# A change to a kernel

A Trainium2 kernel in raw Bass. Each change is traced through the code before it is run; then its result is given, and at the end why.

## The inputs

From the reference program:

~~~python
kernel_name = 'mk_xattn_seq_d4_seqx_r8_71b4a1'
~~~

The reference program's inputs, by name, type and shape:

~~~text
x: float32 [8, 256, 128]
ctx_512: float32 [8, 64, 64]
mask_BxSxS_ik0: int32 [8, 256, 256]
mask_Bx1xS2_if1: int32 [8, 1, 64]
L0_xattn_Wq: float32 [128, 128]
L0_xattn_Wk: float32 [128, 64]
L0_xattn_Wv: float32 [128, 64]
L0_xattn_Wo: float32 [128, 128]
L0_xattn_gate_w1: float32 [64, 192]
L0_xattn_gate_b1: float32 [64]
L0_xattn_gate_w2: float32 [1, 64]
L0_xattn_gate_b2: float32 [1]
L0_xattn_ent_w: float32 [1, 128]
L0_xattn_ent_b: float32 [1]
L0_xattn_ln_scale: float32 [128]
L0_xattn_ln_bias: float32 [128]
L0_xattn_mem_pos_embed: float32 [1, 64, 128]
L1_xattn_Wq: float32 [128, 128]
L1_xattn_bq: float32 [128]
L1_xattn_Wk: float32 [64, 128]
L1_xattn_bk: float32 [128]
L1_xattn_Wv: float32 [64, 128]
L1_xattn_bv: float32 [128]
L1_xattn_Wo: float32 [128, 128]
L1_xattn_bo: float32 [128]
L2_xattn_norm_g: float32 [128]
L2_xattn_norm_b: float32 [128]
L2_xattn_sa_kv: float32 [6, 128, 2048]
L2_xattn_sa_q: float32 [6, 128, 1024]
L2_xattn_sa_ow: float32 [6, 1024, 128]
L2_xattn_sa_ob: float32 [6, 128]
L2_xattn_ca_kv: float32 [6, 64, 2048]
L2_xattn_ca_q: float32 [6, 128, 1024]
L2_xattn_ca_ow: float32 [6, 1024, 128]
L2_xattn_ca_ob: float32 [6, 128]
L2_xattn_ff_w1: float32 [6, 128, 512]
L2_xattn_ff_b1: float32 [6, 512]
L2_xattn_ff_w2: float32 [6, 512, 128]
L2_xattn_ff_b2: float32 [6, 128]
L2_xattn_pre_g: float32 [6, 128]
L2_xattn_pre_b: float32 [6, 128]
L3_xattn_Wq: float32 [128, 128]
L3_xattn_bq: float32 [128]
L3_xattn_Wk: float32 [64, 128]
L3_xattn_bk: float32 [128]
L3_xattn_Wv: float32 [64, 128]
L3_xattn_bv: float32 [128]
L3_xattn_gamma: float32 [128]
L3_xattn_beta: float32 [128]
~~~

## The kernel

This version passes the check below. Parts that the changes do not touch are left out, as marked.

~~~python
from contextlib import ExitStack
import numpy as np
import concourse.bass as bass
from concourse import mybir
F32 = mybir.dt.float32
F32R = mybir.dt.float32r
BF16 = mybir.dt.bfloat16
I32 = mybir.dt.int32
ALU = mybir.AluOpType
ACT = mybir.ActivationFunctionType
AX = mybir.AxisListType
NB, SEQ, DM = 8, 256, 128
NCTX, DC = 64, 64
TOK = NB * SEQ
NT = TOK // 128
NLAYER, NH, HD, FF = 6, 16, 64, 512
NHP = NH // 2
CK = NB * NCTX
H0 = 16
NG, GT = 4, 4
GTOK = GT * 128
NEG = -float(2 ** 33)
BIG = 3.0e38
COLS = ["gate_b1", "gate_b2", "ent_b", "l1_bq", "l1_bk", "l1_bv", "l3_bq", "l3_bk", "norm_g", "norm_b"]
COL = {n: i for i, n in enumerate(COLS)}
PRE_G, PRE_B, FFB = len(COLS), len(COLS) + NLAYER, len(COLS) + 2 * NLAYER
NCOL = FFB + NLAYER * 4
ROWS = ["ln_scale", "ln_bias", "l1_bo"]
ROWS3 = ["l3_bv", "l3_gamma", "l3_beta"]
ROW = {n: i for r in (ROWS, ROWS3) for i, n in enumerate(r)}
# ... lines 31 to 34 left out
def offsets(parts):
    at, out = 0, {}
    for name, rows, n in parts:
# ... lines 38 to 40 left out
class Queues:
# ... lines 42 to 45 left out
    def put(self, engine, call, after=(), signal=True, by=1, sem=None):
        waits = []
        for s, v in flat(after):
            if v > self.waited[engine].get(s, 0):
                self.waited[engine][s] = v
                waits = [w for w in waits if w[0] != s] + [(s, v)]
        sem = sem or engine
        if signal:
            self.count[sem] = self.count.get(sem, 0) + by
        self.work[engine].append((waits, call, sem if signal else None, by))
        return (sem, self.count.get(sem, 0))
    def run(self, engine, handle, sems):
        for waits, call, sem, by in self.work[engine]:
# ... lines 59 to 61 left out
            if sem:
                ins.then_inc(sems[sem], by)
def flat(after):
    if isinstance(after, tuple) and len(after) == 2 and isinstance(after[0], str):
        return [after]
    out = []
    for a in after:
        out += flat(a)
    return out
class Ring:
    def __init__(self, views):
        self.views, self.at = views, 0
        self.freed, self.held = [[] for _ in views], [False] * len(views)
    def take(self):
        if all(self.held):
            raise ValueError("every buffer is held")
        while self.held[self.at]:
            self.at = (self.at + 1) % len(self.views)
        i = self.at
        self.held[i] = True
        self.at = (i + 1) % len(self.views)
        return i, self.views[i], self.freed[i]
    def free(self, i, after):
        self.freed[i], self.held[i] = flat(after), False
class Background:
    def __init__(self):
        self.chains = []
    def start(self, chain):
        self.chains.append(chain)
    def tick(self, times=1):
        for _ in range(times):
            for chain in list(self.chains):
                try:
# ... lines 95 to 100 stand in the diff
def decoder_kernel(nc, A, out):
    q = Queues(["pe", "act", "dve", "pool", "sp"])
    ctx = ExitStack()
    with ctx:
        def sb(name, shape, dt=F32):
            return ctx.enter_context(nc.sbuf_tensor(name, shape, dt))
        def mm(o, l, r, start=True, stop=True, after=(), signal=False):
            return q.put("pe", lambda e: e.matmul(o, l, r, start=start, stop=stop), after, signal)
        def mm3(o, l, r, after=(), signal=False, more=False):
            mm(o, l[0], r[0], True, False, after)
            mm(o, l[0], r[1], False, False)
            return mm(o, l[1], r[0], False, not more, (), signal)
        def tr(o, i, after=(), signal=False):
            return q.put("pe", lambda e: e.transpose(o, i, ident[:, :]), after, signal)
        def act(o, i, f=ACT.Copy, bias=0.0, scale=1.0, accum=None, after=()):
            if f == ACT.Copy:
                return q.put("act", lambda e: e.copy(o, i), after)
            if accum is None:
                return q.put("act", lambda e: e.activation(o, i, f, bias=bias, scale=scale), after)
            return q.put("act", lambda e: e.activation(o, i, f, bias=bias, scale=scale, accum_out=accum), after)
        def copy(eng, o, i, after=()):
            if eng == "act":
                return act(o, i, after=after)
            return q.put(eng, lambda e: e.tensor_copy(o, i), after)
        def tt(eng, o, a, b, op, after=()):
            return q.put(eng, lambda e: e.tensor_tensor(o, a, b, op), after)
        def ts(eng, o, a, s1, s2, op0, op1=None, after=()):
            if op1 is None:
                return q.put(eng, lambda e: e.tensor_scalar(o, a, s1, None, op0), after)
            return q.put(eng, lambda e: e.tensor_scalar(o, a, s1, s2, op0, op1), after)
        def stt(o, a, s, b, op0, op1, after=()):
            return q.put("dve", lambda e: e.scalar_tensor_tensor(out=o, in0=a, scalar=s, in1=b, op0=op0, op1=op1), after)
        def red(o, i, op, after=()):
            return q.put("dve", lambda e: e.tensor_reduce(o, i, AX.X, op), after)
        def recip(o, i, after=()):
            return q.put("dve", lambda e: e.reciprocal(o, i), after)
        def fill(eng, o, v, after=()):
            return q.put(eng, lambda e: e.memset(o, v), after)
        def load(o, i, group, after=()):
            return q.put("sp", lambda e: e.dma_start(o, i), after, by=16, sem="ld_" + group)
        def tables(after=()):
            q.put("act", lambda e: e.preload_act_table_set("natural_log_exp_and_others"), after, signal=False)
# ... lines 143 to 145 left out
        maskb = sb("maskb", [128, NT, SEQ], BF16)
        big_hi = sb("big_hi", [128, 8192], F32R)
        big_lo = sb("big_lo", [128, 8192], F32R)
        vals = sb("vals", [128, 8192])
        ag_hi = sb("ag_hi", [128, 2048], F32R)
        ag_lo = sb("ag_lo", [128, 2048], F32R)
        wv_hi = sb("wv_hi", [128, 1024], F32R)
        wv_lo = sb("wv_lo", [128, 1024], F32R)
        wo = sb("wo", [128, NHP, DM])
        stage = sb("stage", [128, 3072])
        uHH = sb("uHH", [128, CK + NCTX], F32R)
        uLL = sb("uLL", [128, CK + NCTX], F32R)
        mHH = sb("mHH", [128, CK], F32R)
        mLL = sb("mLL", [128, CK], F32R)
        work = sb("work", [128, 3, 1024])
        lnbuf = sb("lnbuf", [128, 2, 512])
        pt = sb("pt", [128, 2, 1024])
        ident = sb("ident", [128, 128])
        cols = sb("cols", [128, NCOL])
        rows = sb("rows", [128, len(ROWS), DM])
        lrows = sb("lrows", [128, 3, DM])
        rowscale = sb("rowscale", [128, NT])
        maskrow = sb("maskrow", [128, CK], BF16)
        ones = sb("ones", [128, 128], BF16)
        hmask = sb("hmask", [128, H0])
        st = sb("st", [128, 3, GT, 6])
        mv = sb("mv", [128, 3, GT, 2])
# ... lines 173 to 176 left out
        cmx = sb("cmx", [128, 4, 16])
        csum = sb("csum", [128, 4, 16])
        crec = sb("crec", [128, 4, 16])
        gate = sb("gate", [128, NT])
        rmask = sb("rmask", [128, NB])
        rinv = sb("rinv", [128, NB])
        psums = [ctx.enter_context(nc.psum_tensor(f"ps{i}", [128, 512], F32)) for i in range(8)]
        bank = Ring(psums)
        slot = Ring([work[:, i, :] for i in range(3)])
        lnslot = Ring([lnbuf[:, i, :] for i in range(2)])
        ptslot = Ring([pt[:, i, :] for i in range(2)])
        smslot = Ring(list(range(4)))
        csslot = Ring(list(range(4)))
        stslot = Ring(list(range(3)))
        vals_free = [[] for _ in range(4)]
        tn_free = [[] for _ in range(NG)]
        tn_ready = [None] * NG
        t_ready = [[] for _ in range(NT)]
        S = {}
        back = Background()
        def f(ap):
            return ap.bitcast(F32)
        def col(name):
            return cols[:, COL[name]:COL[name] + 1]
# ... lines 201 to 203 left out
        def split_sb(i, hi, lo, after, wr=()):
            a = act(hi, i, after=[after, wr])
            return [a, tt("pool", lo, i, f(hi), ALU.subtract, after=[a])]
        so, n_small = offsets(SMALL)
        so3, n_small3 = offsets(SMALL3)
        assert n_small <= 1536
        ctxT = stage[:, 2560:3072]
        wv_raw0 = stage[:, 1536:2560]
        def small(name, o=so):
            at, r, n = o[name]
            return stage[0:r, at:at + n]
        xT = vals[:, 0:TOK]
        kT0, v1 = vals[:, TOK:TOK + CK], vals[:, TOK + CK:TOK + 2 * CK]
        k1, vw = wo[:, 4:8, :], wo[:, 0:4, :]
        loaded_xT = load(xT, A["xT"], "xT")
# ... lines 219 to 221 left out
        loaded = load(hmask[:, :], A["hmask"], "in")
# ... lines 223 to 225 left out
        loaded_cols = load(cols[:, :], A["cols"], "cols")
        mi = lnbuf[:, 0, :].bitcast(I32)
        loaded_m2 = load(mi, A["mask2"].rearrange("(o k) -> o k", o=1).to_broadcast([128, CK]), "m2")
# ... lines 229 to 234 left out
        ones_set = fill("pool", ones[:, :], 1.0)
        entw = work[:, 0, 0:NB * NB].rearrange("p (b c) -> p b c", b=NB)
        entw_zero = fill("pool", entw, 0.0)
        mrow_zero = fill("pool", maskrow[:, :], 0.0)
        i, ps, freed = bank.take()
# ... lines 240 to 249 left out
        i, ps, freed = bank.take()
        for a in range(NB // 2):
            v1_read = mm(ps[:, DM * a:DM * a + DM], v1[:, 128 * a:128 * a + 128], small("wo1"), after=[freed, kv1_ready],
# ... lines 253 to 261 left out
        for b in range(NB):
            z2 = copy("dve", entw[:, b, b:b + 1], small("entw"), after=[entw_zero, loaded])
        i, ps, freed = bank.take()
        for b in range(NB):
            last = mm(ps[0:NB, 0:SEQ], entw[:, b, :], xT[:, SEQ * b:SEQ * b + SEQ], b == 0, b == NB - 1,
                      after=[freed, z2, loaded_xT], signal=(b == NB - 1))
        e_bank = i
        def entropy_gate(buf):
# ... lines 270 to 278 left out
            yield
            k = recip(e_s[:, 2:3], e_s[:, 1:2], after=[k])
            k = ts("dve", e_p, e_p, e_s[:, 2:3], None, ALU.mult, after=[k])
            k = ts("dve", e_l, e_p, 1e-9, None, ALU.add, after=[k])
            k = act(e_g, e_l, ACT.Ln, after=[k])
            yield
            k = tt("dve", e_g, e_g, e_p, ALU.mult, after=[k])
            k = red(e_s[:, 3:4], e_g, ALU.add, after=[k])
            k = ts("dve", e_s[:, 4:5], e_s[:, 3:4], -1.0, None, ALU.is_lt, after=[k])
            k = ts("dve", e_s[:, 8:16], ident[0:NB, 0:NB], e_s[:, 4:5], None, ALU.mult, after=[k, loaded_id])
            yield
            i, ps, freed = bank.take()
            k = mm(ps[:, 0:NB], e_1, e_s[:, 8:16], after=[freed, k, o8], signal=True)
# ... lines 292 to 297 stand in the diff
                       None, ALU.mult, after=[slot.freed[j], loaded])
                S["mh", c] = k
            return [S["mh", c] for c in range(len(heads))]
        def store_stack(ps, dst, m, after):
            a = act(dst, ps[:, :], after=[m, after])
            return tt("dve", dst[64:128, :], ps[64:128, :], f(dst[64:128, :]), ALU.subtract, after=[a])
        C_hi = big_hi[:, :].rearrange("p (b h k) -> p b h k", b=NB, h=NH)
        C_lo = big_lo[:, :].rearrange("p (b h k) -> p b h k", b=NB, h=NH)
# ... lines 306 to 311 stand in the diff
            j, WM, _ = slot.take()
            wm = masked_heads(j, WM, "wq0", range(8 * half, 8 * half + 8))
            for c in range(8):
                i, ps, freed = bank.take()
                m = mm(ps[:, :], WM[:, 128 * c:128 * c + 128], kT0, after=[freed, wm[c], kT0_ready], signal=True)
                k = split(ps[:, :].rearrange("p (b k) -> p b k", b=NB), C_hi[:, :, 8 * half + c, :],
# ... lines 318 to 325 stand in the diff
        for par in range(2):
            j, WM, _ = slot.take()
            wm = masked_heads(j, WM, "wo0T", range(par, 16, 2))
            for half in range(2):
                i, ps, freed = bank.take()
                for twice in range(2):
                    m = mm(ps[64 * twice:64 * twice + 64, :], small("wv0"), WM[:, 512 * half:512 * half + 512],
                           after=[freed, wm], signal=True)
                k = store_stack(ps, H_first[par][:, 512 * half:512 * half + 512], m, [])
                bank.free(i, k)
                h_ready.append(k)
            slot.free(j, m)
        back.tick()
        def self_weights(qT, kT, got, ag_free):
            ready = []
            for half in range(2):
                for par in range(2):
                    i, ps, freed = bank.take()
                    p = slice(64 * par, 64 * par + 64)
                    for c in range(4):
                        hp = 4 * half + c
                        m = mm(ps[:, 128 * c:128 * c + 128], kT[p, 128 * hp:128 * hp + 128], qT[p, 128 * hp:128 * hp + 128],
                               after=[freed, got], signal=(c == 3))
                    at = slice(1024 * half + 512 * par, 1024 * half + 512 * par + 512)
                    k = split(ps[:, :], ag_hi[:, at], ag_lo[:, at], [m, ag_free])
                    bank.free(i, k)
                    ready.append(k)
            S["A"] = ready
            return m
# ... lines 355 to 402 stand in the diff
                i, buf, freed = lnslot.take()
# ... lines 404 to 416 stand in the diff
                        i, ps, freed = bank.take()
                        r = H[par][:, 512 * half:512 * half + 512]
                        at = NCTX * ((b - par) % NB)
                        for n, part in enumerate((uHH, uLL)):
                            m = mm(ps[:, :], part[:, at:at + 2 * NCTX], r, n == 0, n == 1,
# ... lines 422 to 437 stand in the diff
                b = n // 2
                cs = slice(128 * n, 128 * n + 128)
                j, P, pfreed = slot.take()
                x, _, xfreed = csslot.take()
                subs = []
                for half in range(2):
                    i, ps, freed = bank.take()
                    hs = slice(8 * half, 8 * half + 8)
                    m = mm3(ps[:, :], (tn_hi[:, cs], tn_lo[:, cs]), (C_hi[:, b, hs, :], C_lo[:, b, hs, :]),
# ... lines 447 to 453 stand in the diff
                           cmx[:, x, hs].unsqueeze(2).to_broadcast([128, 8, NCTX]), ALU.subtract, after=[k, pfreed])
                    bank.free(i, k)
# ... lines 456 to 461 stand in the diff
                P3 = P.rearrange("p (h k) -> p h k", h=NH)
                k = red(csum[:, x, :], P3, ALU.add, after=[a])
                k = recip(crec[:, x, :], csum[:, x, :], after=[k])
                k = tt("pool", P3, P3, crec[:, x, :].unsqueeze(2).to_broadcast([128, NH, NCTX]), ALU.mult, after=[k])
                csslot.free(x, k)
                state[n] = [j, P, k]
            def turn(n):
                j, P, p_ready = state[n]
# ... lines 470 to 480 left out
            def output(n):
# ... lines 482 to 487 left out
                vals_free[n // GT] = [m]
                bank.free(i, finish(n, ps[:, 0:DM], m))
            for n in range(NT + 3):
                if 1 <= n <= NT:
                    normal(n - 1)
                if n < NT:
                    scores(n)
                back.tick()
                if n >= 3:
                    output(n - 3)
                    if (n - 3) % GT == GT - 1:
                        back.start(chain((n - 3) // GT))
# ... lines 500 to 505 stand in the diff
            for c, src in enumerate(srcs):
                k = q.put("dve", bn_call(st[:, x, c, :], src), [after[c], xfreed])
                if c == n // 2 - 1:
                    yield
            for c in range(n):
                k2 = q.put("dve", aggr_call(mv[:, x, c, :], st[:, x, c, :]), [k])
            v, y, w = ve[:, x, 0, 0:n], ve[:, x, 1, 0:n], ve[:, x, 2, 0:n]
            k = ts("dve", v, mv[:, x, 0:n, 1], eps, None, ALU.add, after=[k2])
            a = act(y, v, ACT.Ln, after=[k])
            a = act(y, y, ACT.Exp, scale=-0.5, after=[a])
            yield
            k = tt("dve", w, v, y, ALU.mult, after=[a])
            k = tt("dve", w, w, y, ALU.mult, after=[k])
            k = ts("dve", w, w, -0.5, 1.5, ALU.mult, ALU.add, after=[k])
            return x, tt("dve", mv[:, x, 0:n, 1], w, y, ALU.mult, after=[k])
        def load_bias(l, r, after):
            S["lrows", r] = load(lrows[:, r, :], A["lrows"][l, r:r + 1, :].to_broadcast([128, DM]), f"bias{r}", after)
        def layer_norm(g, gcol, bcol, l, r, keep=False):
            j, buf, jfreed = lnslot.take()
# ... lines 525 to 546 left out
            if keep:
                S["kept", g] = (j, buf, a)
            else:
                s = slice(GTOK * g, GTOK * g + GTOK)
                tn_ready[g] = split_sb(buf, tn_hi[:, s], tn_lo[:, s], a, tn_free[g])
                lnslot.free(j, tn_ready[g])
            yield
        norm = (col("norm_g"), col("norm_b"))
        def finish0(n, ps, m):
            if n % GT == 0:
                S["h"] = lnslot.take()
                S["h_done"] = []
# ... lines 559 to 565 stand in the diff
            return k
        def first_and_second(g):
            (j, buf, _), done = S["h_of", g]
            x, k = yield from statistics([buf[:, 128 * c:128 * c + 128] for c in range(GT)], 1e-5, [[k] for k in done])
            for c in range(GT):
                h = buf[:, 128 * c:128 * c + 128]
                kx = ts("dve", h, h, mv[:, x, c, 0:1], mv[:, x, c, 1:2], ALU.subtract, ALU.mult, after=[k])
            stslot.free(x, kx)
            h3 = buf.rearrange("p (n d) -> p n d", n=GT)
            k = tt("pool", h3, h3, rows[:, ROW["ln_scale"], :].unsqueeze(1).to_broadcast([128, GT, DM]), ALU.mult,
                   after=[kx, loaded_rows])
            k = tt("pool", h3, h3, rows[:, ROW["ln_bias"], :].unsqueeze(1).to_broadcast([128, GT, DM]), ALU.add, after=[k])
            yield
# ... lines 579 to 585 left out
            at = 2048 * g
            tT, q1 = vals[:, at:at + 512], vals[:, at + 512:at + 1024]
# ... lines 588 to 608 left out
            x, _, xfreed = csslot.take()
# ... lines 610 to 627 left out
            e = copy("act", tT, ps[:, :], after=[m])
            bank.free(i, e)
            yield
            i, ps, freed = bank.take()
            for c in range(GT):
                m = mm(ps[:, 128 * c:128 * c + 128], tT[:, 128 * c:128 * c + 128], vw[:, g, :],
                       after=[freed, e, vw_ready], signal=(c == GT - 1))
            vals_free[g] = [m]
            S["stage_read"] = m
            yield
            tv = t[:, GT * g:GT * g + GT, :]
            k = tt("dve", tv, ps[:, :].rearrange("p (n d) -> p n d", n=GT), tv, ALU.add, after=[m])
            bank.free(i, k)
# ... lines 641 to 651 stand in the diff
        V = vals[:, 0:4096].rearrange("p (n e) -> p n e", n=GT)
        oT = vals[:, 4096:8192].rearrange("p (b h k) -> p b h k", b=2, h=NHP)
        hT = vals[:, :].rearrange("p (g c k) -> p g c k", g=NG, c=4)
        w1, w2 = stage[:, 0:512], stage[:, 512:1024]
        def load_self(l, after):
            load(stage[:, 0:1024], A["wqT"][l], "self", after)
            load(stage[:, 1024:2048], A["wkT"][l], "self", after)
            return load(stage[:, 2048:3072], A["wv"][l], "self", after)
        def load_cross(l, after):
            load(stage[:, 0:1024], A["cqT"][l], "cross", after)
            load(stage[:, 1024:1536], A["ckT"][l], "cross", after)
            load(stage[:, 1536:2048], A["cvT"][l], "cross", after)
            return load(stage[:, 2048:3072], A["co"][l], "cross", after)
        def a_slice(h):
            hp, par = h // 2, h % 2
            at = 1024 * (hp // 4) + 512 * par + 128 * (hp % 4)
            return ag_hi[:, at:at + 128], ag_lo[:, at:at + 128]
        def w_project(g, hp, after):
            s = slice(GTOK * g, GTOK * g + GTOK)
            ready = []
# ... lines 672 to 692 left out
        def unit_scores(g, hp, b):
            j, P, pfreed = slot.take()
            x, _, xfreed = smslot.take()
            P4 = P.rearrange("p (a h k) -> p a h k", a=2, h=2)
            ex = []
            for a in range(2):
# ... lines 699 to 703 left out
                for h in range(2):
# ... lines 705 to 707 left out
                    ex.append(act(P4[:, a, h, :], P4[:, a, h, :], ACT.Exp, bias=nmx[:, x, c:c + 1], scale=-1.0,
                                  accum=den[:, x, c:c + 1], after=[k]))
# ... lines 710 to 765 left out
        def feed_forward(l, g):
# ... lines 767 to 776 left out
            lnslot.free(j, m)
            yield
            i, ps, freed = bank.take()
            for a in range(GT):
                for c in range(4):
                    m = mm(ps[:, 128 * a:128 * a + 128], hT[:, g, c, 128 * a:128 * a + 128], w2[:, 128 * c:128 * c + 128],
                           c == 0, c == 3, after=[freed, ev[c], S["w12"]], signal=(a == GT - 1 and c == 3))
            tv = t[:, GT * g:GT * g + GT, :]
            k = tt("dve", tv, ps[:, :].rearrange("p (n d) -> p n d", n=GT), tv, ALU.add,
                   after=[m, t_ready[GT * g:GT * g + GT]])
            bank.free(i, k)
            for n in range(GT * g, GT * g + GT):
# ... lines 789 to 804 stand in the diff
            v_free = [vals_free[0], vals_free[1]]
            w_project(0, 0, w_free[0])
            w_project(0, 1, w_free[1])
            scored, turned = {}, {}
# ... lines 809 to 824 stand in the diff
                    w_free[hp] = [S["scores_read"]]
                    S["tn_units", g] = S["scores_read"]
                    if g + 1 < NG:
                        w_project(g + 1, hp, w_free[hp])
                elif g == 0 and hp + 2 < NHP:
                    w_project(0, hp + 2, w_free[hp + 2])
# ... lines 831 to 833 left out
                if 2 <= s < 6 and g < NG:
                    v_project(g, 1, s - 2, [v_free, S["v_used", 1] if g else []])
                if 10 <= s < 14 and g + 1 < NG:
# ... lines 837 to 854 left out
            done = {}
            for what, lhs, rhs, dst in (("G", kT, qT, ag_hi), ("H", vT, co, ag_lo)):
                done[what] = []
                for par in range(2):
                    for half in range(2):
                        i, ps, freed = bank.take()
                        p = slice(64 * par, 64 * par + 64)
                        for c in range(4):
                            hp = 4 * half + c
                            for o in range(2):
                                m = mm(ps[64 * o:64 * o + 64, 128 * c:128 * c + 128], lhs[p, 64 * hp:64 * hp + 64],
                                       rhs[p, 128 * hp:128 * hp + 128], after=[freed, got_cross],
                                       signal=(c == 3 and o == 1))
                        at = slice(1024 * par + 512 * half, 1024 * par + 512 * half + 512)
                        k = store_stack(ps, dst[:, at], m, [S["A_read"]])
# ... lines 870 to 882 stand in the diff
                bank.free(i, k)
# ... lines 884 to 979 stand in the diff
        @block.tensor
        def _(e):
            q.run("pe", e, sems)
        @block.scalar
        def _(e):
            q.run("act", e, sems)
        @block.vector
        def _(e):
            q.run("dve", e, sems)
        @block.gpsimd
        def _(e):
            q.run("pool", e, sems)
        @block.sync
        def _(e):
            q.run("sp", e, sems)
# ... lines 995 to 1000 left out
def store_call(o, i):
    return lambda e: e.dma_start(o, i)
def layout(inputs):
# ... lines 1004 to 1006 left out
    def pack(parts, values):
        at, n = offsets(parts)
        a = np.zeros((128, n), np.float32)
        for name, rows, w in parts:
# ... lines 1011 to 1020 left out
    A = {
# ... lines 1022 to 1040 left out
    cols = np.zeros((128, NCOL), np.float32)
# ... lines 1042 to 1062 left out
~~~

## The check

Each version is built for the chip and then run in the instruction-level simulator with its race detector on. The run must end, and the outputs must be finite and agree with the reference within bounds. A version can fail by a data race, a semaphore race, a deadlock, NaN or inf, wrong values, a read of memory that it has not written, or a refusal by the build. The simulator fills memory that was never written with NaN and refuses most reads of bytes that still belong to an earlier tile.

## Change 1, to the kernel above

~~~diff
--- before.py
+++ after.py
@@ -95,6 +95,9 @@
                     next(chain)
                 except StopIteration:
                     self.chains.remove(chain)
+    def until(self, marks, mark):
+        while mark not in marks:
+            self.tick()
     def drain(self):
         while self.chains:
             self.tick()
@@ -292,6 +295,45 @@
             k = copy("dve", rmask[:, :], ps[:, 0:NB], after=[k])
             bank.free(i, k)
             S["rmask"] = ts("dve", rinv[:, :], rmask[:, :], -1.0, 1.0, ALU.mult, ALU.add, after=[k])
+        def output_gate(buf):
+            pooled, gbias = buf[0:64, 96:96 + NB], buf[0:64, 104:104 + NB]
+            k = red(pooled, ctxT[0:64, :].rearrange("c (b k) -> c b k", b=NB), ALU.add, after=[loaded])
+            k = ts("dve", pooled, pooled, 1.0 / NCTX, None, ALU.mult, after=[k])
+            i, ps, freed = bank.take()
+            k = mm(ps[0:64, 0:NB], small("g1p"), pooled, after=[freed, k], signal=True)
+            bias_set = ts("dve", gbias, ps[0:64, 0:NB], cols[0:64, COL["gate_b1"]:COL["gate_b1"] + 1], None, ALU.add,
+                          after=[k, loaded_cols])
+            bank.free(i, bias_set)
+            gi, gps, gfreed = bank.take()
+            silu = lnbuf[0:64, 1, :]
+            read = []
+            for g in range(NG):
+                i, ps, freed = bank.take()
+                m = mm(ps[0:64, :], small("g1x"), xT[:, GTOK * g:GTOK * g + GTOK], after=[freed, loaded_xT], signal=True)
+                yield
+                halves = [(slice(SEQ * b, SEQ * b + SEQ), gbias[:, 2 * g + b:2 * g + b + 1]) for b in range(2)]
+                for at, bias in halves:
+                    a = act(silu[:, at], ps[0:64, at], ACT.Sigmoid, bias=bias, after=[m, bias_set, read])
+                for at, bias in halves:
+                    h = stt(silu[:, at], ps[0:64, at], bias, silu[:, at], ALU.add, ALU.mult, after=[a])
+                bank.free(i, h)
+                yield
+                for n in range(GT):
+                    read = mm(gps[:, GT * g + n:GT * g + n + 1], silu[:, 128 * n:128 * n + 128], small("g2"),
+                              after=[h, gfreed], signal=(n == GT - 1))
+            S["gate"] = act(gate[:, :], gps[:, 0:NT], ACT.Sigmoid, bias=col("gate_b2"), after=[read])
+            bank.free(gi, S["gate"])
+            tables()
+            S["gate_in"] = [h, read]
+            yield
+            m01 = ts("dve", lnbuf[:, 1, :], mi, 0.0, None, ALU.not_equal, after=[loaded_m2, read])
+            S["mrow"] = ts("dve", maskrow[0:1, :], mi[0:1, :], 0.0, NEG, ALU.is_equal, ALU.mult,
+                           after=[loaded_m2, mrow_zero])
+            cm = tt("dve", lnbuf[:, 0, :], ctxT, lnbuf[:, 1, :], ALU.mult, after=[m01, S["mrow"], loaded])
+            yield
+            S["m_parts"] = split_sb(lnbuf[:, 0, :], mHH[:, :], mLL[:, :], cm)
+            lnslot.free(0, S["m_parts"])
+            lnslot.free(1, cm)
         def masked_heads(j, buf, src, heads):
             for c, h in enumerate(heads):
                 k = ts("pool" if c % 4 == 3 else "dve", buf[:, 128 * c:128 * c + 128], small(src), hmask[:, h:h + 1],
@@ -306,6 +348,7 @@
         Vp = vals[:, :].rearrange("p (b h d) -> p b h d", b=NB, h=NHP)
         j0, buf0, _ = slot.take()
         back.start(entropy_gate(buf0))
+        back.start(output_gate(buf0))
         back.tick()
         c_ready = []
         for half in range(2):
@@ -318,8 +361,8 @@
                           C_lo[:, :, 8 * half + c, :], [m])
                 bank.free(i, k)
                 c_ready = [k]
+                back.tick()
             slot.free(j, m)
-            back.tick()
         kT0_read = m
         h_ready = []
         H_first = (wv_hi, wv_lo)
@@ -355,48 +398,9 @@
         a_read = self_weights(pt[:, 0, :], pt[:, 1, :], got_a, [])
         ptslot.free(0, a_read)
         ptslot.free(1, a_read)
-        pooled, gbias = buf0[0:64, 96:96 + NB], buf0[0:64, 104:104 + NB]
-        k = red(pooled, ctxT[0:64, :].rearrange("c (b k) -> c b k", b=NB), ALU.add, after=[loaded])
-        k = ts("dve", pooled, pooled, 1.0 / NCTX, None, ALU.mult, after=[k])
-        i, ps, freed = bank.take()
-        k = mm(ps[0:64, 0:NB], small("g1p"), pooled, after=[freed, k], signal=True)
-        k = ts("dve", gbias, ps[0:64, 0:NB], cols[0:64, COL["gate_b1"]:COL["gate_b1"] + 1], None, ALU.add,
-               after=[k, loaded_cols])
-        bank.free(i, k)
-        gi, gps, gfreed = bank.take()
-        j, zs, jfreed = slot.take()
-        j2, sg, jfreed2 = slot.take()
-        gate_reads = []
-        for g in range(NG):
-            i, ps, freed = bank.take()
-            m = mm(ps[0:64, :], small("g1x"), xT[:, GTOK * g:GTOK * g + GTOK], after=[freed, loaded_xT], signal=True)
-            at = 512 * (g % 2)
-            for b in range(2):
-                za = ts("dve", zs[0:64, at + SEQ * b:at + SEQ * b + SEQ], ps[0:64, SEQ * b:SEQ * b + SEQ],
-                        gbias[:, 2 * g + b:2 * g + b + 1], None, ALU.add,
-                        after=[m, k, jfreed, gate_reads[g - 2] if g >= 2 else []])
-            bank.free(i, za)
-            z2, s2 = zs[0:64, at:at + GTOK], sg[0:64, at:at + GTOK]
-            a = act(s2, z2, ACT.Sigmoid, after=[za, jfreed2])
-            h = tt("dve", z2, z2, s2, ALU.mult, after=[a])
-            for n in range(GT):
-                last_g = mm(gps[:, GT * g + n:GT * g + n + 1], z2[:, 128 * n:128 * n + 128], small("g2"),
-                            after=[h, gfreed], signal=(n == GT - 1))
-            gate_reads.append(last_g)
-        gate_ready = act(gate[:, :], gps[:, 0:NT], ACT.Sigmoid, bias=col("gate_b2"), after=[last_g])
-        tables()
-        bank.free(gi, gate_ready)
-        slot.free(j, last_g)
-        slot.free(j2, h)
         back.drain()
-        slot.free(j0, [za, S["rmask"]])
-        xT_read = [last_g, last, flat(tn_ready), kT0_read, v1_read]
-        m01 = ts("dve", lnbuf[:, 1, :], mi, 0.0, None, ALU.not_equal, after=[loaded_m2])
-        mrow = ts("dve", maskrow[0:1, :], mi[0:1, :], 0.0, NEG, ALU.is_equal, ALU.mult, after=[loaded_m2, mrow_zero])
-        cm = tt("dve", lnbuf[:, 0, :], ctxT, lnbuf[:, 1, :], ALU.mult, after=[m01, mrow, loaded])
-        m_parts = split_sb(lnbuf[:, 0, :], mHH[:, :], mLL[:, :], cm)
-        lnslot.free(0, m_parts)
-        lnslot.free(1, cm)
+        slot.free(j0, [S["gate_in"], S["rmask"]])
+        xT_read = [S["gate_in"], last, flat(tn_ready), kT0_read, v1_read]
         def self_mask():
             mask_v = A["mask"].rearrange("(n p) k -> p n k", p=128)
             for n in range(0, NT, 2):
@@ -404,13 +408,12 @@
                 raw = buf.bitcast(I32).rearrange("p (n k) -> p n k", n=2)
                 ld = load(raw, mask_v[:, n:n + 2, :], f"mask{i}", after=freed)
                 yield
-                k = ts("dve", maskb[:, n:n + 2, :], raw, 0.0, NEG, ALU.is_equal, ALU.mult, after=[ld])
+                k = ts("pool", maskb[:, n:n + 2, :], raw, 0.0, NEG, ALU.is_equal, ALU.mult, after=[ld])
                 lnslot.free(i, k)
                 k = red(rowscale[:, n:n + 2], maskb[:, n:n + 2, :], ALU.max, after=[k])
                 S["mask"] = ts("dve", rowscale[:, n:n + 2], rowscale[:, n:n + 2], 0.0, -0.125, ALU.is_equal, ALU.mult,
                                after=[k])
-        def values_through(H, after, free_of):
-            ready = {}
+        def values_through(H, after, free, ready):
             for b in range(NB):
                 for par in range(2):
                     for half in range(2):
@@ -422,16 +425,17 @@
                                    after=[freed, after, u_parts], signal=(n == 1))
                         p = slice(64 * par, 64 * par + 64)
                         e = copy("act" if half else "dve", Vp[p, b, 4 * half:4 * half + 4, :],
-                                 ps[p, :].rearrange("p (h d) -> p h d", h=4), after=[m, free_of(b)])
+                                 ps[p, :].rearrange("p (h d) -> p h d", h=4), after=[m, free])
                         bank.free(i, e)
                         ready.setdefault(b, []).append(e)
-                if b % 2:
-                    back.tick()
+                yield
             S["H_read"] = m
-            return ready
+        def first_values(ready):
+            yield from values_through(H_first, h_ready, xT_read, ready)
+            S["Wv"] = split_sb(wv_raw0, wv_hi[:, :], wv_lo[:, :], ("ld_wv0", 16), S["H_read"])
         back.start(self_mask())
-        v_ready = values_through(H_first, h_ready, lambda b: xT_read)
-        S["Wv"] = split_sb(wv_raw0, wv_hi[:, :], wv_lo[:, :], ("ld_wv0", 16), S["H_read"])
+        v_ready = {}
+        back.start(first_values(v_ready))
         def cross_tiles(scale, c_ready, v_ready, masked, finish, chain):
             state = {}
             def scores(n):
@@ -447,7 +451,7 @@
                             after=[freed, c_ready, tn_ready[n // GT]], signal=not masked, more=masked)
                     if masked:
                         mr = maskrow[:, NCTX * b:NCTX * b + NCTX].unsqueeze(1).to_broadcast([128, 8, NCTX])
-                        m = mm(ps[:, :], ones[:, :], mr, False, True, after=[mrow, ones_set], signal=True)
+                        m = mm(ps[:, :], ones[:, :], mr, False, True, after=[S["mrow"], ones_set], signal=True)
                     v = ps[:, :].rearrange("p (h k) -> p h k", h=8)
                     k = red(cmx[:, x, hs], v, ALU.max, after=[m, xfreed])
                     k = tt("dve", P[:, 512 * half:512 * half + 512].rearrange("p (h k) -> p h k", h=8), v,
@@ -456,6 +460,9 @@
                     subs.append(k)
                 tn_free[n // GT] = [m]
                 S["c_used"] = m
+                state[n] = [j, P, x, subs]
+            def exponents(n):
+                j, P, x, subs = state[n]
                 state[n] = [j, P, x, act(P, P, ACT.Exp, scale=scale, after=[subs])]
             def normal(n):
                 j, P, x, a = state[n]
@@ -500,6 +507,8 @@
                 if 2 <= n < NT + 2:
                     turn(n - 2)
                 back.tick()
+                if n < NT:
+                    exponents(n)
         def statistics(srcs, eps, after):
             x, _, xfreed = stslot.take()
             n = len(srcs)
@@ -559,7 +568,7 @@
             _, buf, freed = S["h"]
             c = n % GT
             k = stt(buf[:, 128 * c:128 * c + 128], ps, gate[:, n:n + 1], t[:, n, :], ALU.mult, ALU.add,
-                    after=[m, freed, gate_ready, t_ready[n]])
+                    after=[m, freed, S["gate"], t_ready[n]])
             S["h_done"].append(k)
             if c == GT - 1:
                 S["h_of", n // GT] = (S["h"], S["h_done"])
@@ -641,11 +650,11 @@
             k = tt("pool", tv, tv, rows[:, ROW["l1_bo"], :].unsqueeze(1).to_broadcast([128, GT, DM]), ALU.add, after=[k])
             for c in range(GT):
                 t_ready[GT * g + c] = [k]
+            S["over", 0, g] = True
             yield
             yield from layer_norm(g, *norm, 0, 0)
         for r in range(3):
             load_bias(0, r, [])
-        back.drain()
         cross_tiles(float(DM // H0) ** -0.5, c_ready, v_ready, False, finish0, first_and_second)
         w_hi = big_hi[:, :].rearrange("p (c b h k) -> p c b h k", c=NHP, b=2, h=2)
         w_lo = big_lo[:, :].rearrange("p (c b h k) -> p c b h k", c=NHP, b=2, h=2)
@@ -789,16 +798,90 @@
                 t_ready[n] = [k]
             vals_free[g] = [m]
             S["stage_read"] = m
-            yield
+            S["over", l + 1, g] = True
+            yield
+        ctx3 = stage[0:64, 1536:1536 + CK]
+        stores = []
+        out_v = out.rearrange("(n p) d -> p n d", p=128)
+        def small3(name):
+            at, r, n = so3[name]
+            return stage[0:r, 1024 + at:1024 + at + n]
+        def last_block(g):
+            got, room = S["last_in"], vals_free[g]
+            at = 2048 * g
+            tT, qT3 = vals[:, at:at + 512], vals[:, at + 512:at + 1024]
+            w3, kT3, v3 = vals[:, at + 1024:at + 1280], vals[:, at + 1280:at + 1408], vals[:, at + 1408:at + 1536]
+            c3 = ctx3[:, 128 * g:128 * g + 128]
+            i, ps, freed = bank.take()
+            mm(ps[:, 0:128], small3("wk3"), c3, after=[freed, got])
+            m = mm(ps[:, 128:256], c3, small3("wv3"), signal=True)
+            k3_ready = ts("dve", kT3, ps[:, 0:128], col("l3_bk"), None, ALU.add, after=[m, room])
+            v3_ready = tt("dve", v3, ps[:, 128:256], rows[:, ROW["l3_bv"], :], ALU.add, after=[m, room])
+            bank.free(i, v3_ready)
+            i, ps, freed = bank.take()
+            for c in range(GT):
+                m = tr(ps[:, 128 * c:128 * c + 128], t[:, GT * g + c, :], after=[freed, t_ready[GT * g + c]],
+                       signal=(c == GT - 1))
+            e = copy("act", tT, ps[:, :], after=[m, room])
+            bank.free(i, e)
+            yield
+            i, ps, freed = bank.take()
+            m = mm(ps[:, :], small3("wq3"), tT, after=[freed, e, got], signal=True)
+            q_ready = act(qT3, ps[:, :], ACT.Identity, bias=col("l3_bq"), after=[m])
+            bank.free(i, q_ready)
+            yield
+            i, ps, freed = bank.take()
+            for c in range(2):
+                m = mm(ps[64 * c:64 * c + 64, 0:SEQ], kT3[:, NCTX * c:NCTX * c + NCTX], qT3[:, SEQ * c:SEQ * c + SEQ],
+                       after=[freed, q_ready, k3_ready], signal=(c == 1))
+            x, _, xfreed = csslot.take()
+            k = red(cmx[:, x, 0:1], ps[:, 0:SEQ], ALU.max, after=[m, xfreed])
+            k = ts("dve", cmx[:, x, 1:2], cmx[:, x, 0:1], -float(DM) ** -0.5, None, ALU.mult, after=[k])
+            e = act(w3, ps[:, 0:SEQ], ACT.Exp, bias=cmx[:, x, 1:2], scale=float(DM) ** -0.5,
+                    accum=csum[:, x, 0:1], after=[k])
+            bank.free(i, e)
+            yield
+            k = recip(crec[:, x, 0:1], csum[:, x, 0:1], after=[e])
+            k = ts("dve", v3, v3, crec[:, x, 0:1], None, ALU.mult, after=[k, v3_ready])
+            csslot.free(x, k)
+            yield
+            i, ps, freed = bank.take()
+            i2, ps2, freed2 = bank.take()
+            for c in range(GT):
+                p = slice(64 * (c // 2), 64 * (c // 2) + 64)
+                o = (ps if c < 2 else ps2)[:, DM * (c % 2):DM * (c % 2) + DM]
+                m = mm(o, w3[p, 128 * (c % 2):128 * (c % 2) + 128], v3[p, :], after=[freed, freed2, k, e],
+                       signal=(c % 2 == 1))
+            yield
+            j, buf, jfreed = lnslot.take()
+            b3 = buf.rearrange("p (n d) -> p n d", n=GT)
+            for c, o in enumerate((ps, ps2)):
+                r = tt("dve", b3[:, 2 * c:2 * c + 2, :], o[:, 0:256].rearrange("p (n d) -> p n d", n=2),
+                       t[:, GT * g + 2 * c:GT * g + 2 * c + 2, :], ALU.add, after=[m, jfreed, t_ready[GT * g]])
+            bank.free(i, r)
+            bank.free(i2, r)
+            x, k = yield from statistics([buf[:, DM * c:DM * c + DM] for c in range(GT)], 1e-6, [[r]] * GT)
+            for c in range(GT):
+                h = buf[:, DM * c:DM * c + DM]
+                kx = ts("dve", h, h, mv[:, x, c, 0:1], mv[:, x, c, 1:2], ALU.subtract, ALU.mult, after=[k])
+            stslot.free(x, kx)
+            k = tt("dve", b3, b3, rows[:, ROW["l3_gamma"], :].unsqueeze(1).to_broadcast([128, GT, DM]), ALU.mult,
+                   after=[kx])
+            k = tt("dve", b3, b3, rows[:, ROW["l3_beta"], :].unsqueeze(1).to_broadcast([128, GT, DM]), ALU.add, after=[k])
+            s = q.put("sp", store_call(out_v[:, GT * g:GT * g + GT, :], b3), [k], by=16, sem=f"store{g}")
+            lnslot.free(j, s)
+            stores.append(s)
         def after_cross(l):
             def chain(g):
                 yield from layer_norm(g, cols[:, PRE_G + l:PRE_G + l + 1], cols[:, PRE_B + l:PRE_B + l + 1], l, 2, True)
                 yield from feed_forward(l, g)
                 if l + 1 < NLAYER:
                     yield from layer_norm(g, *norm, l + 1, 0)
+                else:
+                    yield from last_block(g)
             return chain
         w_free = {hp: [S["c_used"]] for hp in range(NHP)}
-        staged = [S["Wv"], S["rmask"], c_ready, v1_read, xT_read]
+        staged = [S["rmask"], c_ready, v1_read, xT_read]
         units = [(g, hp, b) for g in range(NG) for hp in range(NHP) for b in range(2)]
         wo_read = []
         for l in range(NLAYER):
@@ -809,16 +892,18 @@
             for n in range(len(units) + 3):
                 g, hp, b = units[n] if n < len(units) else (NG, 0, 0)
                 s = n % 16
+                if n < 3:
+                    back.tick(2)
                 if g < NG:
                     scored[n] = unit_scores(g, hp, b)
                 if n >= 1 and n - 1 in scored:
                     scored[n - 1] = unit_normal(scored[n - 1])
                 if n == 3:
-                    back.drain()
+                    back.until(S, ("over", l, NG - 1))
                     S["Wo"] = load(wo[:, :, :], A["wo"][l].rearrange("p (c d) -> p c d", c=NHP), "wo",
                                    [S["stage_read"], wo_read])
                     S["oT_free", 0], S["oT_free", 1] = vals_free[2], vals_free[3]
-                    got_cross = load_cross(l, [staged, S["stage_read"]])
+                    got_cross = load_cross(l, [staged, S["Wv"], S["stage_read"]])
                 if n >= 3:
                     unit_values(*units[n - 3], turned.pop(n - 3))
                 if g < NG and b == 1:
@@ -870,13 +955,12 @@
                         bank.free(i, k)
                         done[what].append(k)
                 back.tick()
-            if l + 1 < NLAYER:
-                got = load_self(l + 1, m)
+            got = load_self(l + 1, m) if l + 1 < NLAYER else [m]
             for h in range(NH):
                 par, hp = h % 2, h // 2
                 i, ps, freed = bank.take()
                 G = ag_hi[:, 1024 * par + 128 * hp:1024 * par + 128 * hp + 128]
-                mm(ps[:, :], G, mHH[:, :], True, False, after=[freed, done["G"], m_parts])
+                mm(ps[:, :], G, mHH[:, :], True, False, after=[freed, done["G"], S["m_parts"]])
                 m = mm(ps[:, :], G, mLL[:, :], False, True, signal=True)
                 v = ps[:, :].rearrange("p (b k) -> p b k", b=NB)
                 k = split(v, C_hi[:, :, h, :], C_lo[:, :, h, :], [m, list(w_free.values())])
@@ -884,96 +968,25 @@
                 c_ready = [k]
                 if h % 4 == 3:
                     back.tick()
-            v_ready = values_through((ag_lo[:, 0:1024], ag_lo[:, 1024:2048]), done["H"], lambda b: self_read)
-            staged = [S["H_read"]]
-            if l + 1 < NLAYER:
-                staged = [self_weights(stage[:, 0:1024], stage[:, 1024:2048], got, [S["H_read"]])]
-                S["Wv"] = split_sb(stage[:, 2048:3072], wv_hi[:, :], wv_lo[:, :], got, S["wv_read"])
-            load(w1, A["w1"][l], "w12", staged)
-            S["w12"] = load(w2, A["w2"][l], "w12", staged)
+            v_ready = {}
+            def values_and_weights(l, v_ready, after, free, got):
+                yield from values_through((ag_lo[:, 0:1024], ag_lo[:, 1024:2048]), after, free, v_ready)
+                staged = [S["H_read"]]
+                if l + 1 < NLAYER:
+                    staged = [self_weights(stage[:, 0:1024], stage[:, 1024:2048], got, [S["H_read"]])]
+                    yield
+                    S["Wv"] = split_sb(stage[:, 2048:3072], wv_hi[:, :], wv_lo[:, :], got, S["wv_read"])
+                load(w1, A["w1"][l], "w12", staged)
+                S["w12"] = load(w2, A["w2"][l], "w12", staged)
+                if l + 1 == NLAYER:
+                    load(ctx3, A["ctxT"], "last", got)
+                    load(rows[:, :, :], A["rows3"].rearrange("(o r) d -> o r d", o=1).to_broadcast([128, len(ROWS3), DM]),
+                         "last")
+                    S["last_in"] = load(stage[:, 1024:1024 + n_small3], A["small3"], "last", got)
+            back.start(values_and_weights(l, v_ready, done["H"], self_read, got))
             cross_tiles(0.125, c_ready, v_ready, True, finish2, after_cross(l))
             w_free = {hp: [S["c_used"]] for hp in range(NHP)}
-            staged = S["Wv"]
-        back.drain()
-        staged = [staged, S["stage_read"]]
-        load(rows[:, :, :], A["rows3"].rearrange("(o r) d -> o r d", o=1).to_broadcast([128, len(ROWS3), DM]), "last")
-        load(ctxT[0:64, :], A["ctxT"], "last", staged)
-        got = load(stage[:, 0:n_small3], A["small3"], "last", staged)
-        qT3, tT, kT3 = vals[:, 0:TOK], vals[:, TOK:2 * TOK], vals[:, 3 * TOK:3 * TOK + CK]
-        v3 = vals[:, 3 * TOK + CK:3 * TOK + 2 * CK].rearrange("p (a d) -> p a d", a=NB // 2)
-        wT = vals[:, 2 * TOK:2 * TOK + 4 * SEQ].rearrange("p (a k) -> p a k", a=NB // 2)
-        i, ps, freed = bank.take()
-        m = mm(ps[:, :], small("wk3", so3), ctxT[0:64, :], after=[freed, got], signal=True)
-        k3_ready = act(kT3, ps[:, :], ACT.Identity, bias=col("l3_bk"), after=[m, vals_free])
-        bank.free(i, k3_ready)
-        i, ps, freed = bank.take()
-        for a in range(NB // 2):
-            m = mm(ps[:, DM * a:DM * a + DM], ctxT[0:64, 128 * a:128 * a + 128], small("wv3", so3), after=[freed, got],
-                   signal=(a == NB // 2 - 1))
-        v3_ready = tt("dve", v3, ps[:, :].rearrange("p (a d) -> p a d", a=NB // 2),
-                      rows[:, ROW["l3_bv"], :].unsqueeze(1).to_broadcast([128, NB // 2, DM]), ALU.add,
-                      after=[m, vals_free, got])
-        bank.free(i, v3_ready)
-        stores = []
-        out_v = out.rearrange("(n p) d -> p n d", p=128)
-        def last_block(a):
-            i, ps, freed = bank.take()
-            for c in range(GT):
-                m = tr(ps[:, 128 * c:128 * c + 128], t[:, GT * a + c, :], after=[freed, t_ready[GT * a + c]],
-                       signal=(c == GT - 1))
-            s = slice(GTOK * a, GTOK * a + GTOK)
-            e = copy("act", tT[:, s], ps[:, :], after=[m, vals_free])
-            bank.free(i, e)
-            yield
-            i, ps, freed = bank.take()
-            m = mm(ps[:, :], small("wq3", so3), tT[:, s], after=[freed, e, got], signal=True)
-            q_ready = act(qT3[:, s], ps[:, :], ACT.Identity, bias=col("l3_bq"), after=[m])
-            bank.free(i, q_ready)
-            yield
-            i, ps, freed = bank.take()
-            for c in range(2):
-                b = 2 * a + c
-                m = mm(ps[64 * c:64 * c + 64, 0:SEQ], kT3[:, NCTX * b:NCTX * b + NCTX], qT3[:, SEQ * b:SEQ * b + SEQ],
-                       after=[freed, q_ready, k3_ready], signal=(c == 1))
-            x, _, xfreed = csslot.take()
-            k = red(cmx[:, x, 0:1], ps[:, 0:SEQ], ALU.max, after=[m, xfreed])
-            k = ts("dve", cmx[:, x, 1:2], cmx[:, x, 0:1], -float(DM) ** -0.5, None, ALU.mult, after=[k])
-            e = act(wT[:, a, :], ps[:, 0:SEQ], ACT.Exp, bias=cmx[:, x, 1:2], scale=float(DM) ** -0.5,
-                    accum=csum[:, x, 0:1], after=[k, vals_free])
-            bank.free(i, e)
-            yield
-            k = recip(crec[:, x, 0:1], csum[:, x, 0:1], after=[e])
-            k = ts("dve", v3[:, a, :], v3[:, a, :], crec[:, x, 0:1], None, ALU.mult, after=[k, v3_ready])
-            csslot.free(x, k)
-            yield
-            i, ps, freed = bank.take()
-            i2, ps2, freed2 = bank.take()
-            for c in range(GT):
-                p = slice(64 * (c // 2), 64 * (c // 2) + 64)
-                o = (ps if c < 2 else ps2)[:, DM * (c % 2):DM * (c % 2) + DM]
-                m = mm(o, wT[p, a, 128 * (c % 2):128 * (c % 2) + 128], v3[p, a, :], after=[freed, freed2, k, e],
-                       signal=(c % 2 == 1))
-            yield
-            j, buf, jfreed = lnslot.take()
-            b3 = buf.rearrange("p (n d) -> p n d", n=GT)
-            for c, o in enumerate((ps, ps2)):
-                r = tt("dve", b3[:, 2 * c:2 * c + 2, :], o[:, 0:256].rearrange("p (n d) -> p n d", n=2),
-                       t[:, GT * a + 2 * c:GT * a + 2 * c + 2, :], ALU.add, after=[m, jfreed, t_ready[GT * a]])
-            bank.free(i, r)
-            bank.free(i2, r)
-            x, k = yield from statistics([buf[:, DM * c:DM * c + DM] for c in range(GT)], 1e-6, [[r]] * GT)
-            for c in range(GT):
-                h = buf[:, DM * c:DM * c + DM]
-                kx = ts("dve", h, h, mv[:, x, c, 0:1], mv[:, x, c, 1:2], ALU.subtract, ALU.mult, after=[k])
-            stslot.free(x, kx)
-            k = tt("dve", b3, b3, rows[:, ROW["l3_gamma"], :].unsqueeze(1).to_broadcast([128, GT, DM]), ALU.mult, after=[kx])
-            k = tt("dve", b3, b3, rows[:, ROW["l3_beta"], :].unsqueeze(1).to_broadcast([128, GT, DM]), ALU.add, after=[k])
-            s = q.put("sp", store_call(out_v[:, GT * a:GT * a + GT, :], b3), [k], by=16, sem=f"store{a}")
-            lnslot.free(j, s)
-            stores.append(s)
-        for a in range(NG):
-            back.start(last_block(a))
-            back.tick(3)
+            staged = []
         back.drain()
         sems = {n: ctx.enter_context(nc.semaphore("s_" + n)) for n in q.count}
         block = ctx.enter_context(nc.Block())
~~~

### Trace

1. Hunks in order.
 - `Background.until(marks, mark)`: ticks until a key is in `S`.
 - `output_gate(buf)`: the gate becomes a generator. It uses `buf0` columns 96:112, `lnbuf[:,1,:]` as `silu`, one bank `gi` held throughout and one bank per group. The `m01/mrow/cm/m_parts` block moves in.
 - Start of `output_gate`; the tick moves inside the C loop (8 per half).
 - The inline gate is removed; `slot.free(j0, ...)` and `xT_read` use `S["gate_in"]`.
 - `self_mask`: one `ts` moves from dve to pool.
 - `values_through` becomes a generator with `free` and `ready`; `first_values` wraps it.
 - `cross_tiles`: `S["mrow"]`; Exp moves to `exponents(n)`.
 - `S["gate"]` in `finish0`; `S["over", 0, g]`; the drain before the first `cross_tiles` is removed.
 - `last_block(g)` works in `vals[2048g..]`, stage 1024:2048 and `rows`.
 - Units loop: `back.tick(2)` for n<3, `until` in place of drain at n==3, `S["Wv"]` in the `load_cross` waits.
 - `got` in the last layer, `values_and_weights` chain, old tail removed.

2. Can the waits form a cycle? `put` appends to the queues in Python order and each returned tuple is a count already reached by earlier puts. A wait therefore names only earlier instructions, and the Python order is a valid serial schedule. The one literal wait, `("ld_wv0", 16)`, was there before and its load is in omitted lines. Hang can come only from `until` at build time: it needs its mark. At l=0 the key `("over",0,3)` is set by `first_and_second(3)`, started in the first `cross_tiles`; at l≥1 `S["over", l + 1, g]` of `feed_forward(l-1,3)` sets `("over",l,3)`. Both chains are in `back`, so the loop ends.

3. `output_gate` data. Does `silu` get overwritten while read? Group 0: `read=[]`, both Sigmoids wait `m` and `bias_set`; both `stt` wait the second Sigmoid's count; four matmuls wait `h`, the fourth signals. Group 1: the Sigmoids wait `read`, the fourth matmul of group 0. Matmuls complete in program order per the Trainium skill's TensorE page, so the earlier three are done. Group 3 is the same; `gate` waits the last `read`. Shapes: `silu[:,128n..]` is [64,128], `g2` gives one column of `gps`. The 16 columns 4g+n are each single-matmul groups, so a later start that clears the bank's bits loses no partial sum.

4. Operands of the new `stt`: in0 in PSUM, in1 and scalar in SBUF, all from partition 0; only one tensor is in PSUM. ACT reads `ps` before DVE does, ordered by `after=[a]`, so no bank conflict. `gbias` is written by `bias_set`, which ACT waits; DVE's own later read in `stt` waits an ACT op that itself waited.

5. `lnbuf` ownership. `mi` sits in slot 0. `m01` writes slot 1 after `read`; `cm` overwrites slot 0 after `m01` and `S["mrow"]`, the two readers of `mi`. The frees happen inside the chain, and `back.drain()` precedes `back.start(self_mask())`, so no printed taker gets a slot early. `buf0` columns 96:112 against the entropy gate: its slices are in omitted lines; the old code also placed these columns in `buf0`. `j0` is freed with `gate_in` and `rmask`, and `h` follows every read of `gbias`.

6. Banks in the C loop: entropy holds one, `gi` one, a gate group one across a yield, the loop one. That is within 8. `kT0_read = m` still names the loop's last matmul, because the generators have their own locals.

7. `self_mask` on pool: SBUF int32 in, bf16 SBUF out, no PSUM. The `red` on DVE waits the pool count. The load into a slot waits `freed`, so each `ld_mask{i}` increment follows the consumer of the previous one.

8. Could `lnslot` run out now that the mask is not drained? Ticks run two per iteration. The mask takes at tick 1 and finishes at tick 9. `finish0(0)` takes in iteration 3 after tick 7: one slot mask, one slot h. At tick 8 the mask frees its own slot before taking again; tick 9 (iteration 4) ends it. The next take is by a group-0 chain after iteration 6 or by `finish0(4)`. Two suffice.

9. `v_ready` filled in time? `first_values` yields once per b. Output(0) comes after 7 ticks, so b 0..6 exist; output(2) needs b=1. At tick 9 `S["Wv"]` is set. `Vp` writes wait `xT_read`, which holds the gate, `kT0_read` and `v1_read` readers of `vals`. Group 0's chain starts after tick 13, past all eight b.

10. Later layers. `values_and_weights` runs 8 ticks of values, tick 9 `self_weights`, tick 10 `Wv` and the `w12` loads. The first `feed_forward` starts only after tick 13, so it sees the current `S["w12"]`. `self_weights` waits `S["H_read"]`, a PE matmul issued after the G reads of `ag_hi` and the H reads of `ag_lo`. `w1/w2` wait its last matmul, which read stage 0:2048. All arguments are passed in, so no late binding of `l` or `got`.

11. Is `until` too weak against drain? `over` is set after `S["stage_read"]` and `vals_free[g]`, so the stage and `wo` loads and `oT_free` have current waits. What remains is the layer norm of group 3, whose `tn_ready[3]` is first needed when g=2 units project ahead, n≥32. Ticks within the units loop lie in omitted lines; the self-block chains need them too. `load_cross` adds `S["Wv"]`, which covers stage 2048:3072.

12. `last_block(g)`. `room` is the feed-forward matmul reading `hT[:, g]`, exactly `vals[2048g..2048g+2047]`; new slices end at 1536. `c3` is [64,128], giving kT3 [128,128] and v3 [128,128]. Who writes `rows`, `ctx3`, `small3`? The three "last" loads: stage 1024 up and 1536:2048 after `got=[m]`, the last H matmul that read ckT, cvT and co. `rows` has no own wait, but sp has already waited on later-layer PE work that depends on the pool adds reading `rows`. The PE waits `S["last_in"]` (48), and DVE waits that PE. `n_small3` must stay within 512 columns; the list is omitted, three 128-wide weights are read from it.

13. Slots in the tail: chains start 8 ticks apart. `last_block` holds `csslot` over one yield and two banks over one; `lnslot` is held over the two yields of `statistics`. If layer norm plus the first part of `feed_forward` holds for at most 8 ticks, the next group's hold ends before the one after takes. The yields are partly omitted; statistics gives two and the rest looks short.

14. `exponents(n)` runs after both ticks and before `normal(n)` in the next iteration; it waits `subs`. `state[n]` has four items in each phase. Closed.

15. Weighing: no certain fault. The riskiest new access is the `silu` reuse of `lnbuf[:,1,:]`, closed by `after=[m, bias_set, read]` and by `m01` waiting `read`. Remaining doubt is in `lnslot` pressure in the last layer and the omitted `buf0` slices. The forecast is a pass.

Verdict before the run: it passes the check (chance of passing: 77 in 100).

### Result

The version passed the check.

## Why change 1 passed

A near version failed with a data race:

~~~text
PsumBankConflict: PSUM bank conflict (core 0): DVE READ(ps7) and the earlier Activation READ(ps7) both use PSUM bank 7, partitions 0-31, and nothing orders them: the earlier instruction is Activation instruction #14 and engine DVE is only synchronized with Activation instructions through #13.
Prior Instruction I-17616 : ACT Activation out=[dt.float32@lnbuf_set+768:[[1024, 64], [1, 256]]] in=[dt.float32@ps7_set+256:[[512, 64], [1, 256]], dt.float32@work_set+105:[[3072, 64], [1, 1]], 1, 0] func=ActivationFunctionType.Sigmoid  update:S[s_act]++1
[cut]
~~~

From that version to this one:

~~~diff
--- before.py
+++ after.py
@@ -306,5 +306,5 @@
             bank.free(i, bias_set)
             gi, gps, gfreed = bank.take()
-            j, silu = 1, lnbuf[0:64, 1, :]
+            silu = lnbuf[0:64, 1, :]
             read = []
             for g in range(NG):
@@ -312,10 +312,9 @@
                 m = mm(ps[0:64, :], small("g1x"), xT[:, GTOK * g:GTOK * g + GTOK], after=[freed, loaded_xT], signal=True)
                 yield
-                h = []
-                for b in range(2):
-                    at = slice(SEQ * b, SEQ * b + SEQ)
-                    bb = gbias[:, 2 * g + b:2 * g + b + 1]
-                    a = act(silu[:, at], ps[0:64, at], ACT.Sigmoid, bias=bb, after=[m, bias_set, read])
-                    h.append(stt(silu[:, at], ps[0:64, at], bb, silu[:, at], ALU.add, ALU.mult, after=[a]))
+                halves = [(slice(SEQ * b, SEQ * b + SEQ), gbias[:, 2 * g + b:2 * g + b + 1]) for b in range(2)]
+                for at, bias in halves:
+                    a = act(silu[:, at], ps[0:64, at], ACT.Sigmoid, bias=bias, after=[m, bias_set, read])
+                for at, bias in halves:
+                    h = stt(silu[:, at], ps[0:64, at], bias, silu[:, at], ALU.add, ALU.mult, after=[a])
                 bank.free(i, h)
                 yield
~~~

The most fragile place is the gate's shared bank: ScalarE and VectorE both read `ps`, which ScalarE's `Sigmoid` and VectorE's `stt` take as input. The two `for at, bias in halves:` loops keep it right. Both Sigmoids are queued first, so `a` is the second one's count when either `stt(..., after=[a])` waits. No VectorE read of that bank can start before both ScalarE reads are done.

The near version queued Sigmoid and `stt` alternately per `b`. Its first `stt` waited only for the first Sigmoid, while the second Sigmoid, whose waits the first had already met, read columns 256 onward of the same bank. The message prints that Sigmoid as Activation #14 (`ps7_set+256`) and says DVE is synchronized only through #13. The VectorE instruction is not printed; it is likely the `stt` of `b` = 0.

The rule comes from the message and from the Trainium skill's PSUM page: two engines on one bank and quadrant collide, reads against reads and disjoint columns included. That page reports status 1004 and wrong data on trn2 for such reads; the near version on a chip is not run.

Taking `h` as the last `stt` alone is enough for `bank.free(i, h)`, because VectorE's queue is strict FIFO and `h` is its later count.

The trace in hindsight. The forecast was right. Step 4 decided it, with step 3: "both `stt` wait the second Sigmoid's count" and "ACT reads `ps` before DVE does" are exactly what the near version lacked. Step 15 ranked the `silu` reuse as riskiest; the near run failed in the `ps` reads of step 4.

Step 14 is false in "`state[n]` has four items in each phase": `scores` and `exponents` store four, but `normal` stores three, `[j, P, k]`, which `turn` unpacks.

Steps 5, 11 and 13 rested on left-out lines: the entropy slices of `buf0`, the units loop's ticks, and the yields of layer norm and feed-forward. Step 12 left `n_small3` open. Its "the last H matmul that read ckT, cvT and co" is loose: the printed loop gives H `vT` and `co`, and gives `kT` to the G matmuls, which come earlier in the same PE queue, so the wait still covers them. The pass settles these for the simulator.

To carry over. When ScalarE and VectorE both read one PSUM bank and quadrant in pieces, check that each VectorE read is ordered against every ScalarE read there, as here by waiting for the last one, not just against the read of its own columns.
